# A change to a kernel

A Trainium2 kernel in raw Bass. Each change is traced through the code before it is run; then its result is given, and at the end why.

## The inputs

From the reference program:

~~~python
kernel_name = 'mk_xattn_ffn_d2_seqx_r4_552c55'
~~~

The reference program's inputs, by name, type and shape:

~~~text
x: float32 [4, 512, 256]
ctx_1024: float32 [4, 1601, 256]
mask_BxSxS2_bk1: bool [4, 512, 1601]
L0_xattn_W_kv: float32 [256, 512]
L0_xattn_b_kv: float32 [512]
L0_xattn_W_q: float32 [256, 256]
L0_xattn_b_q: float32 [256]
L0_xattn_W1: float32 [256, 1024]
L0_xattn_b1: float32 [1024]
L0_xattn_W2: float32 [1024, 256]
L0_xattn_b2: float32 [256]
L0_ffn_norm_w: float32 [256]
L0_ffn_gate_w: float32 [8, 256]
L0_ffn_gate_b: float32 [8]
L0_ffn_mlp1_w: float32 [8, 512, 256]
L0_ffn_mlp1_b: float32 [8, 512]
L0_ffn_mlp2_w: float32 [8, 256, 256]
L0_ffn_mlp2_b: float32 [8, 256]
L1_xattn_Wq: float32 [256, 1024]
L1_xattn_Wk: float32 [256, 1024]
L1_xattn_Wv: float32 [256, 1024]
L1_xattn_Wo: float32 [1024, 256]
L1_xattn_bo: float32 [256]
L1_ffn_router_w: float32 [256, 64]
L1_ffn_router_b: float32 [64]
L1_ffn_w1: float32 [64, 256, 64]
L1_ffn_b1: float32 [64, 64]
L1_ffn_w2: float32 [64, 64, 256]
L1_ffn_b2: float32 [64, 256]
L1_ffn_sw1: float32 [2, 256, 512]
L1_ffn_sb1: float32 [2, 512]
L1_ffn_sw2: float32 [2, 512, 256]
L1_ffn_sb2: float32 [2, 256]
~~~

## The kernel

This version passes the check below. Parts that the changes do not touch are left out, as marked.

~~~python
from contextlib import ExitStack
import concourse.bass as bass
from concourse import mybir
F32 = mybir.dt.float32
BF16 = mybir.dt.bfloat16
F32R = mybir.dt.float32r
U8 = mybir.dt.uint8
I32 = mybir.dt.int32
U32 = mybir.dt.uint32
ACT = mybir.ActivationFunctionType
ALU = mybir.AluOpType
AX = mybir.AxisListType
P = 128
B, S, D = 4, 512, 256
S2 = 1601
KD = D // P
QT = S // P
NT = B * QT
# ... lines 19 to 32 left out
XT_N = NT // 2
NX = (XT_N * P * TOP1 + NP * (P - 1)) // P
# ... lines 35 to 62 left out
def build_program(nc, x, ctxT, ctx, mask, cols, rows, l0_wqT, l0_wkT, l0_wv, l0_w1, l0_w2, gate_wT,
                  mlp1, mlp2, mlp1_bT, mlp2_b, l1_wp, router_w, l1_w1, l1_w2, l1_b2,
                  x1_w1, x1_w2, x1_b1, out):
    with ExitStack() as ctx_all:
# ... lines 67 to 75 left out
        X = keep("X", [P, NT, D])
# ... lines 77 to 93 left out
        x_m = sb("x_m", [P, XT_N, E1], F32R)
        x_rk = sb("x_rk", [P, XT_N, E1])
        stZ.close()
        stZ, sb = arena()
        x_key = sb("x_key", [P, XT_N, E1])
# ... lines 99 to 207 left out
        x_k = [[sb(f"x_k{j}0", [P, XT_N, TOP1])[:, :, :] for j in range(3)]]
# ... lines 209 to 242 left out
        x_w = [sb("x_w0", [P, XT_N, E1])]
# ... lines 244 to 263 left out
        x_k.append([sb(f"x_k{j}1", [P, XT_N, TOP1])[:, :, :] for j in range(3)])
# ... lines 265 to 275 left out
        x_w.append(sb("x_w1", [P, XT_N, E1]))
# ... lines 277 to 284 left out
        memD = dict(w1r=d_w1r, w2r=d_w2r, w1=d_w1, w2=d_w2, hf=d_hf, h=d_h)
# ... lines 286 to 437 left out
        def ln_dve(dve, s, after=None, batches=range(B)):
# ... lines 439 to 445 left out
        def ln_pe(pe, s, after=None, batches=range(B)):
# ... lines 447 to 451 left out
        def ln_act(act, s, after=None, batches=range(B)):
# ... lines 453 to 944 left out
        def high_hidden(eng, F, mem, u, b, m, KTH, ready, source_unit=None):
            eng.wait_ge(ready, (u if source_unit is None else source_unit) * KTH + m + 1)
            wait_past(eng, F["y"], u - 1)
            if eng is nc.scalar:
                i = eng.activation(mem["h"][b % 2][0][:, m, :], mem["hf"][:, m, :], ACT.Copy)
            else:
                i = eng.tensor_copy(mem["h"][b % 2][0][:, m, :], mem["hf"][:, m, :])
            i.then_inc(F["h_hi"], 1)
# ... lines 953 to 1133 left out
        def mb_pe(pe):
# ... lines 1135 to 1246 left out
            def second(q):
                w = e_w2[:, bass.ds(expert[q], 1), :, :]
                pe.wait_ge(SP_["ht_out"], q + 1)
                pe.wait_ge(BR["pre"], q + 1)
                for k in range(KD):
                    last = pe.matmul(PS[:, 4 + q % 2, 0:D], e_ht[q % 2][:, k, :], w[:, 0, k, :], start=False,
                                     stop=k == KD - 1, skip_group_check=True)
                last.then_inc(SP_["y"], 1)
# ... lines 1255 to 1286 left out
            for q in range(GR * NB):
# ... lines 1288 to 1293 left out
                second(q)
                tick(q)
        def mb_act(act):
# ... lines 1297 to 1379 left out
            for m in range(4):
                m_gelu(act, 7, (m,))
                if m:
                    high_hidden(act, M, memM, 7, 7, m - 1, 4, M["act"])
            high_hidden(act, M, memM, 7, 7, 3, 4, M["act"])
# ... lines 1385 to 1430 left out
        def mb_pool(pool):
# ... lines 1432 to 1436 left out
            def high(v, ms=range(4)):
                for m in ms:
                    high_hidden(pool, M, memM, v, v, m, 4, M["act"])
# ... lines 1440 to 1464 left out
        def mb_dve(dve):
# ... lines 1466 to 1473 left out
            def low(v, ms=range(4)):
                for m in ms:
                    low_hidden(dve, M, memM, v, v, m, 4)
# ... lines 1477 to 1616 left out
                    if q == (11, 12, 13, 14)[b]:
                        routed(b)
                for k, part in enumerate([(0, 0, 2), (0, 2, 4), (0, 4, 6), (0, 6, 8)]):
                    if q == 28 + k:
                        combine(dve, 0, range(*part[1:]))
                if q == 32:
                    ln_stats(dve, 2, 0)
                if q == 33:
                    ln_aggregate(dve, 2, 0)
                    ln_variance(dve, 2, 0)
                    combine(dve, 1, range(0, 1))
                if q == 34:
                    combine(dve, 1, range(1, 3))
                if q == 35:
                    ln_scale(dve, 2, 0)
                if q == 36:
                    combine(dve, 1, range(3, 5))
                if q == 37:
                    combine(dve, 1, range(5, 7))
                if q == 38:
                    combine(dve, 1, range(7, 8))
                    ln_low(dve, 2, 0, 0, 6)
                if q == 39:
                    ln_low(dve, 2, 0, 1, 7)
                if q == 40:
                    ln_stats(dve, 2, 1)
                if q == 41:
                    ln_aggregate(dve, 2, 1)
                    ln_variance(dve, 2, 1)
                if q == 45:
                    ln_scale(dve, 2, 1)
            low(1)
            mask_flag_dve(dve)
            dve.wait_ge(BR["w_hi"], 1)
            dve.tensor_tensor(b_gate[1][:, :, :], b_gate_raw[:, :, :], b_gate[0][:, :, :].bitcast(F32),
                              ALU.subtract).then_inc(BR["w_lo"], 1)
            low(2)
            dve.wait_ge(flag_sum, 8)
            dve.tensor_scalar(flag[0:1, :], PS[0:1, 6, 0:1], 1.0, None, ALU.min).then_inc(flag_sum, 1)
            for b in range(2):
                m_add(b)
                moments(b)
                weighted(b)
                normalised_twice(b)
                low(2 * b + 3, (0, 1))
                turned_low(b)
                low(2 * b + 3, (2, 3))
                low(2 * b + 4, (0, 1))
                two_greatest(b)
                their_places(b)
                ownership(b)
                if b == 0:
                    low(4, (2, 3))
            running_counts(0)
            block_counts(0)
            slots(0)
            owners(0)
            low(6, (2, 3))
            m_add(2)
            moments(2)
            table(0)
            weighted(2)
            low(7, (0, 1))
            normalised_twice(2)
            low(7, (2, 3))
            turned_low(2)
            m_add(3)
            moments(3)
            weighted(3)
            two_greatest(2)
            normalised_twice(3)
            swiglu(0)
            swiglu(1)
            back_out(0)
            for q in range(GR * NB):
                if q + 2 < GR * NB:
                    swiglu(q + 2)
                if q + 1 < GR * NB:
                    back_out(q + 1)
                tick(q)
# ... lines 1697 to 1703 stand in the diff
            "piece", "out", "top", "at", "keys", "wk", "staged", "fill0", "fill1", "scat00", "scat01", "scat10", "scat11")}
        XR |= {"const": (A["qp"], 8), "zero": (A["nb"], 16), "rw_in": (M["w_in"], 64), "rw_hi": (M["w1_hi"], 2),
               "rw_lo": (M["w_lo"], 4), "nm": (A["qp_lo"], 8), "exp": (A["u_hi"], 16), "w": (A["u_lo"], 16),
               "m": (A["o_lo"], 8), "own": (A["csum"], 20), "plan": (A["ctx_lo"], 8), "own_of": (A["nat_lo"], 16),
               "rank": (A["w_lo"], 4), "pos": (A["w_hi"], 2)}
        XT = {"tab": (A["w_in"], 32), "zin0": (A["wv_in"], 32), "zin1": (A["ctxT_in"], 64), "zin2": (A["nat_in"], 128),
              "t": (A["s"], 16), "zt": (A["t_out_act"], 64), "w1c": (A["qp_hi"], 8), "z": (A["u"], 16), "silu": (A["exp"], 32),
              "h": (A["t_out_dve"], 64), "y": (A["ut"], 16), "y_out": (A["norm"], 16), "sum": (A["own"], 64),
              "stored0": (SP_["stored0"], 192), "stored1": (SP_["stored1"], 192), "stored2": (SP_["stored2"], 176),
              "stored3": (SP_["stored3"], 176), "rows0": (SP_["moved0"], 768), "rows1": (SP_["moved1"], 256),
              "rows2": (XR["scat00"][0], 4 * TOP1 * 16), "rows3": (XR["scat01"][0], 4 * TOP1 * 16),
              "b2_in": (SP_["b_in"], 48), "b1_in": (SP_["w_in"], 256), "one": (A["pad"], 4), "wt": (A["o"], 8),
              "wt_out": (A["o_hi"], 8)}
        def wait_from(eng, later, value):
            if value > 0:
                eng.wait_ge(later[0], later[1] + value)
        PIECES = 7
        PL_N, OWN_N = 11, 11
        FIELD = (NP - 1).bit_length()
        BIG23 = float(1 << 23)
        def d_first_sync(sp):
            for g in range(2):
                wait_from(sp, XR[f"fill{g}"], FILLS * 16)
            wait_from(sp, XR["wk"], 1)
            sp.dma_start(memD["w1r"][:, :, :], l1_w1[0].rearrange("(k p) n -> p k n", p=P)).then_inc(DM["w_in"], 16)
            sp.dma_start(memD["w2r"][:, :, :], l1_w2[0].rearrange("(k p) n -> p k n", p=P)).then_inc(DM["w_in"], 16)
        def d_first_pool(pool):
            pool.wait_ge(DM["w_in"], 32)
            pool.tensor_copy(memD["w1"][0][0][:, :, :], memD["w1r"][:, :, :]).then_inc(DM["w1_hi"], 1)
            pool.tensor_copy(memD["w2"][0][0][:, :, :], memD["w2r"][:, :, :]).then_inc(DM["w2_hi"], 1)
        def d_first_low(dve, layer):
            dve.wait_ge(DM[f"w{layer}_hi"], 1)
            dve.tensor_tensor(memD[f"w{layer}"][0][1][:, :, :], memD[f"w{layer}r"][:, :, :],
                              memD[f"w{layer}"][0][0][:, :, :].bitcast(F32), ALU.subtract).then_inc(DM["w_lo"], 1)
        def x_fill(sp, g, part):
            if g == 0 and part == 0:
                wait_from(sp, XR["zero"], 1)
            n0, n1 = part * 12, min(part * 12 + 12, NX)
            sp.dma_start(zs2[g][n0 * P:n1 * P].rearrange("(n p) d -> p n d", p=P),
                         x_zero[:, :].unsqueeze(1).to_broadcast([P, n1 - n0, D])).then_inc(XR[f"fill{g}"][0], 16)
        FILLS = -(-NX // 12)
        def x_router_sync(sp):
            sp.dma_start(x_rw_raw[:, :, :], router_w.rearrange("(k p) e -> p k e", p=P)).then_inc(XR["rw_in"][0], 16)
        def x_b1_sync(sp):
            sp.dma_start(x_b1[:, :], x1_b1).then_inc(XT["b1_in"][0], 16)
        def x_zero_pool(pool):
            pool.memset(x_zero[:, :], 0.0).then_inc(XR["zero"][0], 1)
        CONSTS = 16
        def x_constants(pool):
            H = P // 2
            pool.memset(x_one, 1.0).then_inc(XR["const"][0], 1)
            pool.memset(x_sign[:, 0:H], 1.0).then_inc(XR["const"][0], 1)
            pool.memset(x_sign[:, H:P], -1.0).then_inc(XR["const"][0], 1)
            pool.memset(x_c[:, :, :], 0.0).then_inc(XR["const"][0], 1)
            pool.iota(x_iw[:, :], [[1, P]], base=0, channel_multiplier=0).then_inc(XR["const"][0], 1)
            pool.iota(x_ic[:, :], [[0, 1]], base=0, channel_multiplier=1).then_inc(XR["const"][0], 1)
            wait_from(pool, XR["const"], 6)
            pool.affine_select(out=x_upper, in_=x_one, compare_op=ALU.is_gt, fill=0.0,
                               base=0, pattern=[[1, P]], channel_multiplier=-1).then_inc(XR["const"][0], 1)
            pool.tensor_copy(x_ones[:, :], x_one).then_inc(XR["const"][0], 1)
            pool.tensor_copy(x_siota[:, :], x_iw[:, :]).then_inc(XR["const"][0], 1)
            pool.tensor_copy(x_col[:, 0:1], x_ic[:, :]).then_inc(XR["const"][0], 1)
            wait_from(pool, XR["const"], 10)
            pool.tensor_copy(x_n[:, :], x_siota[:, 0:NP]).then_inc(XR["const"][0], 1)
            pool.tensor_scalar(x_ctab[:, :], x_siota[:, 0:E1], 2.0, float(P), ALU.mult, ALU.add).then_inc(XR["const"][0], 1)
            pool.tensor_copy(x_tri[:, :], x_upper).then_inc(XR["const"][0], 1)
            pool.tensor_scalar(x_col[:, 1:2], x_col[:, 0:1], float(H), -1.0, ALU.is_ge, ALU.mult).then_inc(XR["const"][0], 1)
            wait_from(pool, XR["const"], 14)
            pool.tensor_scalar(x_col[:, 2:3], x_col[:, 1:2], 2.0, 1.0, ALU.mult, ALU.add).then_inc(XR["const"][0], 1)
            wait_from(pool, XR["const"], 15)
            pool.tensor_scalar(x_siota[:, :], x_siota[:, :], x_col[:, 2:3], x_col[:, 1:2], ALU.mult, ALU.add
                               ).then_inc(XR["const"][0], 1)
            wait_from(pool, XR["const"], 16)
        def x_router_act(act):
            wait_from(act, XR["rw_in"], 16)
            act.activation(x_rw[0][:, :, :], x_rw_raw[:, :, :], ACT.Copy).then_inc(XR["rw_hi"][0], 1)
        def x_router_dve(dve):
            wait_from(dve, XR["rw_hi"], 1)
            dve.tensor_tensor(x_rw[1][:, :, :], x_rw_raw[:, :, :], x_rw[0][:, :, :].bitcast(F32),
                              ALU.subtract).then_inc(XR["rw_lo"][0], 1)
# ... lines 1784 to 1866 left out
        def x_ranks(pe, g, bank):
            wait_from(pe, XR["out"], g * PIECES + 4)
            wait_from(pe, XR["m"], 2 * g + 2)
            x_ranks_of(pe, range(QT, XT_N), PS[:, bank, 0:QT * E1])
            for j in range(XT_N):
                last = pe.matmul(PS[:, bank, QT * E1:(QT + 1) * E1], x_ones[:, :], x_m[:, j, :], start=j == 0,
                                 stop=j == XT_N - 1)
# ... lines 1874 to 1899 left out
        def x_positions(dve, g):
            wait_from(dve, XR["plan"], g * PL_N + PL_N)
            wait_from(dve, XR["rank"], 2 * g + 2)
            dve.tensor_tensor(x_rk[:, :, :], x_rk[:, :, :],
                              x_st[:, :, :].rearrange("p n s -> p (n s)").unsqueeze(1).to_broadcast([P, XT_N, E1]), ALU.add
# ... lines 1905 to 1907 left out
        def x_places(dve, g):
            wait_from(dve, XR["pos"], 2 * g + 2)
            for i in range(XT_N):
                dve.max(x_top[g][:, i, :], x_rk[:, i, :]).then_inc(XR["top"][0], 1)
            wait_from(dve, XR["top"], (g + 1) * XT_N)
# ... lines 1913 to 1961 left out
        def x_keys(dve, g, part):
            n = g * KEYS_N
            full = [P, XT_N, E1]
# ... lines 1965 to 1969 left out
            if part == 1:
# ... lines 1971 to 1973 left out
                for i in range(XT_N):
# ... lines 1975 to 1977 left out
            if part == 3:
                wait_from(dve, XR["keys"], n + 10)
                for i in range(XT_N):
# ... lines 1981 to 1991 left out
            if part == 7:
                wait_from(dve, XR["keys"], n + 22)
                for i in range(XT_N):
# ... lines 1995 to 2002 left out
        def x_scatter(pool, g, between=None):
            wait_from(pool, XR["at"], g + 1)
            wait_from(pool, XR[f"fill{g}"], FILLS * 16)
            for i in range(XT_N):
                n = g * XT_N + i
# ... lines 2008 to 2017 left out
        def x_all_scattered(eng, g):
            for i in range(2):
                wait_from(eng, XR[f"scat{g}{i}"], XT_N // 2 * TOP1 * 16)
# ... lines 2021 to 2023 left out
        def x_rows(n):
            g, i = n // XT_N, n % XT_N
            return xt_rows[g][i % len(xt_rows[g])]
        def x_rows_in(n):
            g, i = n // XT_N, n % XT_N
            if g == 0:
                return XT[f"rows{i % 2}"], (i // 2 + 1) * TOP1 * 16
            return XT[f"rows{i % 4}"], ((XT_N // 2 if i % 4 < 2 else 0) + i // 4 + 1) * TOP1 * 16
        def x_gather(pool, g):
            x_stored(pool, (g + 1) * NX)
            for i in range(XT_N):
                n = g * XT_N + i
# ... lines 2036 to 2041 left out
        def x_sum(dve, n, k):
            g, i = n // XT_N, n % XT_N
# ... lines 2044 to 2049 left out
        def d_hidden(pe, u, ms=range(4)):
            g, b = u // B, u % B
            if b == 0:
                pe.wait_ge(DM["w_lo"], g * 2 + 1 if u == 0 else g * 2 + 2)
            if g == 0:
                pe.wait_ge(LN["lo"], (3 * B + b) * 2 + 2)
            if u == FIRST:
                wait_from(pe, XT["zt"], GXN)
                wait_from(pe, XT["silu"], GXN)
            for m in ms:
                wait_past(pe, DM["act"], (u - 1) * 4 + m + 1)
                for k in range(KD):
                    last = split_matmul(pe, PS[:, m, :], [w[:, k, m * P:(m + 1) * P] for w in memD["w1"][g % 2]],
                                        [ZT[:, b, h, k, :] for h in range(2)], k == 0, k == KD - 1)
                last.then_inc(DM["h"], 1)
        def d_silu(act, u, ms=range(4)):
            b1 = COLS["l1_b1"][0] + u // B * 4
            if u == FIRST:
                wait_from(act, XT["sum"], XT_N * TOP1)
            for m in ms:
                act.wait_ge(DM["h"], u * 4 + m + 1)
                wait_past(act, DM["h_lo"], (u - 1) * 4 + m + 1)
                act.activation(memD["hf"][:, m, :], PS[:, m, :], ACT.Silu,
                               bias=C[:, b1 + m:b1 + m + 1]).then_inc(DM["act"], 1)
# ... lines 2074 to 2082 left out
        def d_sync(sp):
# ... lines 2084 to 2090 left out
            def load_chunk(c):
# ... lines 2092 to 2094 left out
                if c < 3:
                    sp.wait_ge(DM["y"], 1)
# ... lines 2097 to 2103 left out
            sp.wait_ge(DM["w_lo"], 2)
            sp.dma_start(memD["w1r"][:, :, :], l1_w1[1].rearrange("(k p) n -> p k n", p=P)).then_inc(DM["w_in"], 16)
            sp.dma_start(memD["w2r"][:, :, :], l1_w2[1].rearrange("(k p) n -> p k n", p=P)).then_inc(DM["w_in"], 16)
            for q in range(GXN):
                c, n = chunk_at(q)
                if n == 0 and c >= 1 and c + 2 < 2 * NXC:
                    load_chunk(c + 2)
                wait_from(sp, XT["y_out"], q + 1)
                sp.dma_start(ys2[q // NX][q % NX * P:(q % NX + 1) * P], xt_y[q % NYX][:, :]).then_inc(XT[f"stored{q % NYX}"][0], 16)
            wait_from(sp, XT["y"], GXN)
            sp.dma_start(d_b2[:, :], l1_b2).then_inc(XT["b2_in"][0], 16)
        def d_pe(pe):
            def second(u, tiles=range(QT)):
                g, b = u // B, u % B
                if tiles[0] == 0:
                    pe.wait_ge(DM["h_lo"], u * 4 + 4)
                    if u == 0:
                        pe.wait_ge(DM["w_lo"], 2)
                    if u == FIRST:
                        wait_from(pe, XT["y_out"], GXN)
                    wait_past(pe, x_done[3], u * 2)
                    if g == ES - 1:
                        wait_from(pe, XT["one"], B)
                        wait_from(pe, XT["wt_out"], b + 1)
                        wait_from(pe, XT["b2_in"], 16)
                for i in tiles:
                    o = PS[:, 4 + i // 2, (i % 2) * D:(i % 2 + 1) * D]
                    for k in range(4):
                        last = split_matmul(pe, o, [h[:, k, i * P:(i + 1) * P] for h in memD["h"][b % 2]],
                                            [w[:, k, :] for w in memD["w2"][g % 2]], k == 0, k == 3 and g < ES - 1)
                    if g == ES - 1:
                        last = pe.matmul(o, d_wT[b][:, i * P:(i + 1) * P], d_b2[:, :], start=False, stop=True)
                if tiles[-1] == QT - 1:
                    last.then_inc(DM["y"], 1)
            def turn_weights(b):
                wait_from(pe, XR["w"], b + 1)
                wait_from(pe, XT["wt_out"], b)
                wait_from(pe, XR["out"], 2 * PIECES)
                for i in range(QT):
                    last = pe.transpose(PS[0:E1, 6, i * P:(i + 1) * P], x_w[b // 2][:, b % 2 * QT + i, :], ident[:, :])
                last.then_inc(XT["wt"][0], 1)
            def turned(q):
                c, n = chunk_at(q)
                if q == 0:
                    pe.wait_ge(DM["act"], FIRST * 4)
                if n == 0:
                    wait_from(pe, XT[f"zin{c % 3}"], (c // 3 + 1) * 16)
                if q < 3:
                    wait_from(pe, XT["zt"], q - 1)
                for k in range(KD):
                    last = pe.transpose(PS[:, q % 2, k * P:(k + 1) * P], xt_z[c % 3][:, n, k * P:(k + 1) * P], ident[:, :])
                last.then_inc(XT["t"][0], 1)
            def first(q):
                wait_from(pe, XT["w1c"], q + 1)
                if q < 3:
                    wait_from(pe, XT["zt"], q + 1)
                if q == 2:
                    wait_from(pe, XT["silu"], 1)
                for k in range(KD):
                    last = pe.matmul(PS[:, 2 + q % 2, 0:P], xt_w1c[q % 3][:, k, :], xt_zt[q % 4][:, k, :], start=k == 0,
                                     stop=k == KD - 1)
                last.then_inc(XT["z"][0], 1)
            pair = {}
            def owner(q):
                g, n = q // NX, q % NX
                if n == 0:
                    wait_from(pe, XR["out"], g * PIECES + 6)
                if n % 4 == 0:
                    four = four_pairs(pe, x_of[g][0:1, n // 4:n // 4 + 1])
                    for j in range(4):
                        pair[q + j] = four[j]
            def second_of(q):
                if q < 2:
                    wait_from(pe, XT["h"], q + 1)
                    pe.wait_ge(x_done[3], FIRST * 2)
                else:
                    wait_from(pe, XT["y_out"], q - 1)
                pe.matmul(PS[:, 4 + q % 2, 0:D], xt_h[q % 3][:, :], xt_w2[:, bass.ds(pair[q], 1), :].squeeze(1), start=True,
                          stop=True).then_inc(XT["y"][0], 1)
            def tick(q):
                if q == 2:
                    x_ranks(pe, 1, 6)
                if q == 14:
# ... lines 2187 to 2193 stand in the diff
            for j in range(2):
                ln_turn(pe, 3, B - 1, j, 7, freed=1)
# ... lines 2196 to 2204 stand in the diff
                turned(q)
            for q in range(2):
                owner(q)
                first(q)
            for q in range(GXN):
                if q + 3 < GXN:
                    turned(q + 3)
                if q + 2 < GXN:
                    owner(q + 2)
                    first(q + 2)
                second_of(q)
                tick(q)
            d_hidden(pe, FIRST)
            for u in range(FIRST, DU):
                if u + 1 < DU:
                    d_hidden(pe, u + 1)
                if u < FIRST + B:
                    turn_weights(u - FIRST)
                second(u)
        def d_act(act):
            def split(g):
                act.wait_ge(DM["w_in"], g * 32 + 32)
                wait_from(act, XT["y"], GXN)
                act.activation(memD["w1"][g][0][:, :, :], memD["w1r"][:, :, :], ACT.Copy).then_inc(DM["w1_hi"], 1)
                act.activation(memD["w2"][g][0][:, :, :], memD["w2r"][:, :, :], ACT.Copy).then_inc(DM["w2_hi"], 1)
            def weights_out(b):
                wait_from(act, XT["wt"], b + 1)
                act.activation(d_wT[b][0:E1, :], PS[0:E1, 6, :], ACT.Copy).then_inc(XT["wt_out"][0], 1)
            def turned(q):
                wait_from(act, XT["t"], q + 1)
                if q == 0:
                    act.wait_ge(DM["y"], 1)
                act.activation(xt_zt[q % 4][:, :, :], PS[:, q % 2, 0:D].rearrange("p (k t) -> p k t", k=KD), ACT.Copy
                               ).then_inc(XT["zt"][0], 1)
            pair = {}
            def weights_of(q):
                g, n = q // NX, q % NX
                if n == 0:
                    wait_from(act, XR["out"], g * PIECES + 6)
                if q == 0:
                    wait_from(act, XT["tab"], 64)
                    act.wait_ge(DM["h_lo"], FIRST * 4)
                if n % 4 == 0:
                    four = four_pairs(act, x_of[g][0:1, n // 4:n // 4 + 1])
                    for j in range(4):
                        pair[q + j] = four[j]
                act.activation(xt_w1c[q % 3][:, :, :], xt_w1[:, bass.ds(pair[q], 1), :, :].squeeze(1), ACT.Copy
                               ).then_inc(XT["w1c"][0], 1)
            def silu(q):
                g, n = q // NX, q % NX
                if n == 0:
                    wait_from(act, XR["out"], g * PIECES + 7)
                if q == 0:
                    act.wait_ge(DM["y"], FIRST)
                wait_from(act, XT["z"], q + 1)
# ... lines 2260 to 2266 stand in the diff
            x_exponentials(act, 2)
            x_logits_out(act, 3, 6)
            x_exponentials(act, 3)
            for q in range(3):
                weights_of(q)
            for q in range(3):
                turned(q)
            for q in range(2):
                silu(q)
            for q in range(GXN):
                if q + 3 < GXN:
                    turned(q + 3)
                    weights_of(q + 3)
                if q + 2 < GXN:
                    silu(q + 2)
            split(1)
            for u in range(FIRST, DU):
                for m in range(4):
                    d_silu(act, u, (m,))
                    high_hidden(act, DM, memD, u, u, m, 4, DM["act"])
                if u < FIRST + B:
                    weights_out(u - FIRST)
        def d_pool(pool):
# ... lines 2290 to 2297 stand in the diff
        def d_dve(dve):
            def add_second(u):
                b = u % B
                dve.wait_ge(DM["y"], u + 1)
                if u >= FIRST:
                    wait_from(dve, XR["staged"], 2 * XT_N)
                if u >= B:
                    dve.wait_ge(x_done[3], (u - B) * 2 + 2)
                if u == DU - 2:
                    wait_from(dve, XT["sum"], (XT_N + 4) * TOP1)
                for h in range(2):
                    xs = X[:, b * QT + 2 * h:b * QT + 2 * h + 2, :]
                    dve.tensor_tensor(xs, PS[:, 4 + h, :].rearrange("p (t d) -> p t d", t=2), xs,
                                      ALU.add).then_inc(x_done[3], 1)
            def low(u):
                for m in range(4):
                    low_hidden(dve, DM, memD, u, u, m, 4)
            def split(g):
                for layer in (1, 2):
                    dve.wait_ge(DM[f"w{layer}_hi"], g + 1)
                    dve.tensor_tensor(memD[f"w{layer}"][g][1][:, :, :], memD[f"w{layer}r"][:, :, :],
                                      memD[f"w{layer}"][g][0][:, :, :].bitcast(F32), ALU.subtract).then_inc(DM["w_lo"], 1)
            def mask(q):
                g, n = q // NX, q % NX
                wait_from(dve, XT["silu"], q + 1)
                if n == 0:
                    wait_from(dve, XR["out"], g * PIECES + 7)
                dve.scalar_tensor_tensor(xt_h[q % 3][:, :], x_siota[:, :], x_thr[g][:, n:n + 1], xt_s[q % 3][:, :],
                                         ALU.is_lt, ALU.mult).then_inc(XT["h"][0], 1)
            def out_of(q):
                wait_from(dve, XT["y"], q + 1)
                if q == 0:
                    dve.wait_ge(DM["y"], FIRST)
                wait_from(dve, XT[f"stored{q % NYX}"], 16 * (q // NYX))
                dve.tensor_copy(xt_y[q % NYX][:, :], PS[:, 4 + q % 2, 0:D]).then_inc(XT["y_out"][0], 1)
            def tick(q):
                if q == 0:
                    x_marked(dve, 3)
                    x_members(dve, 3, B - 1)
                if q == 2:
                    x_ranks_in(dve, 1, 6)
                    x_starts(dve, 1)
                if q == 3:
                    x_positions(dve, 1)
                    x_places(dve, 1)
                if q == 8:
                    x_weights(dve, 3)
                if q == 10:
                    x_owners(dve, 1)
                if q == 14:
                    x_tables_in(dve, 1, 6)
                if q == 18:
                    x_biases_in(dve, 1, 6)
                if 20 <= q < 20 + 2 * KEY_PARTS and q % 2 == 0:
                    x_keys(dve, 1, (q - 20) // 2)
                at = q - NX - 15
                if 0 <= at < 10 * XT_N and at % 10 < TOP1:
                    x_sum(dve, at // 10, at % 10)
# ... lines 2356 to 2362 stand in the diff
            x_greatest(dve, 2)
            add_second(0)
            x_probabilities(dve, 2)
            x_greatest_eight(dve, 2)
# ... lines 2367 to 2373 stand in the diff
            x_greatest_eight(dve, 3)
            for q in range(2):
                mask(q)
            for q in range(GXN):
                if q + 2 < GXN:
                    mask(q + 2)
                out_of(q)
                tick(q)
            for b in range(B):
                wait_from(dve, XT["y"], GXN)
                dve.memset(d_wT[b][E1:E1 + ES, :], 1.0).then_inc(XT["one"][0], 1)
            split(1)
            for u in range(FIRST, DU):
                low(u)
                if u > FIRST:
                    add_second(u - 1)
                n = XT_N + u - FIRST - 1
                if n >= XT_N and n < XT_N + 4:
                    dve.wait_ge(x_done[3], 2 * u)
                    for k in range(TOP1):
                        x_sum(dve, n, k)
            add_second(DU - 1)
            dve.wait_ge(x_done[3], 2 * DU)
            for n in range(XT_N + 4, 2 * XT_N):
                for k in range(TOP1):
                    x_sum(dve, n, k)
        bo_added = sem("c_bo_added")
        def add_bo(pool, b):
            pool.wait_ge(LN["z"], (2 * B + b + 1) * QT)
            pool.tensor_tensor(X[:, b * QT:(b + 1) * QT, :], X[:, b * QT:(b + 1) * QT, :],
                               row("bo").unsqueeze(1).to_broadcast([P, QT, D]), ALU.add).then_inc(bo_added, 1)
        WQ, WK, WV, WO = 0, KD, 2 * KD, 3 * KD
        def chunks(m):
            return [(c, min(512, m["nkp"] - c)) for c in range(0, m["nkp"], 512)]
        def tile_groups(m):
            n = len(m["kt"])
            return [(t, min(4, n - t)) for t in range(0, n, 4)]
        def v_groups(m):
            return tile_groups(m)
        def c_sync(sp, m, F, fast=False):
            if fast:
                for b in range(B):
                    sp.dma_start(c_mu[:, b * QT:(b + 1) * QT, :],
                                 mask[b, :, W0:S2].rearrange("(i p) s -> p i s", p=P)).then_inc(F["mask_in"], 16)
                for b in range(B):
                    wait_past(sp, F["ctx_lo"], b)
                    sp.dma_start(c_cr[:, :, :], ctxT[b, :, W0:S2].rearrange("(k p) s -> p k s", p=P)
                                 ).then_inc(F["ctx_in"], 16)
            def head_pair(pair):
                wait_past(sp, F["w_lo"], pair)
                sp.dma_start(m["wr"][:, :, :], l1_wp[pair]).then_inc(F["w_in"], 16)
                if not fast:
                    def batch(b):
                        it = pair * B + b
                        wait_past(sp, F["ctx_lo"], it)
                        settle(sp)
                        wait_past(sp, F["min"], it * 8)
                        sp.dma_start(g_cr[:, :, :], ctxT[b].rearrange("(k p) s -> p k s", p=P)).then_inc(F["ctx_in"], 16)
                        sp.dma_start(g_mu[:, :, :], mask[b].rearrange("(i p) s -> p i s", p=P)).then_inc(F["mask_in"], 16)
                    each(sp, B, batch, isinstance(pair, int))
            each(sp, PAIRS, head_pair)
        def over_units(eng, fast, start, unit):
            def head_pair(pair):
                start(pair)
                if fast:
                    for b in range(B):
                        unit(pair * B + b, b)
                else:
                    def batch(b):
                        unit(pair * B + b, b)
                    each(eng, B, batch, isinstance(pair, int))
            each(eng, PAIRS, head_pair)
        def c_pe(pe, m, F, fast=False):
            nb = m["sbufs"]
            TB = 2 if fast else 6
            tg, ngr = tile_groups(m), len(tile_groups(m))
            sall = PS[:, 0:4, :].rearrange("p a c -> p (a c)")
            wait_blocks(pe, 2)
            def start(pair):
                pe.wait_ge(F["w_lo"], pair + 1)
                settle(pe)
                if fast:
                    pe.wait_ge(F["ctx_lo"], B)
            def unit(it, b):
                zb = [ZT[:, bass.ds(b, 1), h, :, :] for h in range(2)]
                cc = [c[:, b, :, :] for c in c_c] if fast else g_c
                if not fast:
                    pe.wait_ge(F["ctx_lo"], it + 1)
                wait_past(pe, F["x"], it * 2)
                for k in range(KD):
                    last = split_matmul(pe, PS[:, 4, :], [w[:, WQ + k, :] for w in m["w"]], [z[:, 0, k, :] for z in zb],
                                        k == 0, k == KD - 1)
                last.then_inc(F["q"], 1)
                nch = len(chunks(m))
                for n, (c0, cw) in enumerate(chunks(m)):
                    if n:
                        pe.wait_ge(F["k_lo"], it * nch + n)
                    for k in range(KD):
                        last = split_matmul(pe, PS[:, 5, 0:cw], [w[:, WK + k, :] for w in m["w"]],
                                            [c[:, k, c0:c0 + cw] for c in cc], k == 0, k == KD - 1)
# ... lines 2474 to 2812 left out
        def w_pe(pe, F):
# ... lines 2814 to 2927 left out
            for u in range(UNITS + 2):
                for i in range(QT):
# ... lines 2930 to 2954 left out
                    elif u >= UNITS - 1 and u <= UNITS:
# ... lines 2956 to 2958 left out
                        d_hidden(pe, 0, range(2) if u == UNITS - 1 else range(2, 4))
        def w_act(act, F):
# ... lines 2961 to 3016 left out
            for u in range(UNITS + 1):
                for i in range(QT):
# ... lines 3019 to 3022 left out
                    if i == 0 and u == UNITS:
                        d_silu(act, 0, range(2))
# ... lines 3025 to 3091 left out
        def w_dve(dve, F):
            def low(which, i):
                raw, into = staged(which, i)
                dve.wait_ge(F["w_hi"], SPLITS[which, i])
                dve.tensor_tensor(into[1], raw, into[0].bitcast(F32), ALU.subtract).then_inc(F["w_lo"], 1)
# ... lines 3097 to 3203 left out
            for u in range(UNITS + 2):
                for i in range(QT):
# ... lines 3206 to 3244 left out
                    if i == 0 and u < UNITS:
                        for which, j in splits_in(u - 1):
                            low(which, j)
# ... lines 3248 to 3265 left out
        def g_pe(pe, m, F):
# ... lines 3267 to 3280 left out
            d_hidden(pe, 0)
        def g_act(act, m, F):
# ... lines 3283 to 3294 left out
            d_silu(act, 0, range(2))
# ... lines 3296 to 3438 left out
~~~

## The check

Each version is built for the chip and then run in the instruction-level simulator with its race detector on. The run must end, and the outputs must be finite and agree with the reference within bounds. A version can fail by a data race, a semaphore race, a deadlock, NaN or inf, wrong values, a read of memory that it has not written, or a refusal by the build. The simulator fills memory that was never written with NaN and refuses most reads of bytes that still belong to an earlier tile.

## Change 1, to the kernel above

~~~diff
--- before.py
+++ after.py
@@ -1697,7 +1697,7 @@
         DM = ffn_sems("d", "act")
         attn_done = sem("attn_done")
         DU = ES * B
-        FIRST = 2
+        FIRST = 1
         def from_zero(name):
             return sem(name), 0
         XR = {k: from_zero("x_" + k) for k in (
@@ -2187,7 +2187,6 @@
                     x_tables(pe, 1, 6)
                 if q == 18:
                     x_biases(pe, 1, 6)
-            d_hidden(pe, 1)
             pe.wait_ge(attn_done, 1)
             x_logits(pe, 2, 6)
             second(0, range(2))
@@ -2196,9 +2195,7 @@
                 if j == 0:
                     second(0, range(2, QT))
             x_turn(pe, 2, 6)
-            second(1, range(2))
             x_logits(pe, 3, 6)
-            second(1, range(2, QT))
             x_turn(pe, 3, 6)
             wait_from(pe, XT["tab"], 64)
             for q in range(3):
@@ -2260,7 +2257,6 @@
                 act.activation(xt_s[q % 3][:, :], PS[:, 2 + q % 2, 0:P], ACT.Silu, bias=x_xb[g][:, n:n + 1]
                                ).then_inc(XT["silu"][0], 1)
             d_silu(act, 0, range(2, 4))
-            d_silu(act, 1)
             x_logits_out(act, 2, 6)
             for j in range(2):
                 ln_high(act, 3, B - 1, j, 7)
@@ -2290,8 +2286,6 @@
             for m in range(4):
                 high_hidden(pool, DM, memD, 0, 0, m, 4, DM["act"])
             ln_rstd(pool, 3, [B - 1])
-            for m in range(4):
-                high_hidden(pool, DM, memD, 1, 1, m, 4, DM["act"])
             x_scatter(pool, 1)
             for g in range(2):
                 x_gather(pool, g)
@@ -2356,7 +2350,6 @@
             ln_moments(dve, 3, [B - 1])
             low(0)
             ln_scale(dve, 3, B - 1)
-            low(1)
             for j in range(2):
                 ln_low(dve, 3, B - 1, j, 7)
             x_logits_in(dve, 2, 6)
@@ -2367,7 +2360,6 @@
             x_marked(dve, 2)
             x_members(dve, 2, B - 1)
             x_weights(dve, 2)
-            add_second(1)
             x_logits_in(dve, 3, 6)
             x_greatest(dve, 3)
             x_probabilities(dve, 3)
~~~

### Trace

1. Hunks in order.
 - `FIRST` goes from 2 to 1. It feeds waits on `DM["act"]`, `DM["h_lo"]`, `DM["y"]` and `x_done[3]`, the four engines' tail loops, and `n = XT_N + u - FIRST - 1`.
 - PE loses the early `d_hidden(pe, 1)` (banks 0-3) and both halves of `second(1)` (banks 4, 5).
 - ACT loses `d_silu(act, 1)` (`hf`).
 - Pool loses `high_hidden` for unit 1 (`h[1]`).
 - DVE loses `low(1)`, then `add_second(1)` (`X` tiles 4-7, `x_done[3]`).

2. Is unit 1 still computed exactly once? PE runs `d_hidden(pe, FIRST)`, then for u=1 `d_hidden(pe, 2)`, `turn_weights(0)` and `second(1)`. ACT's `range(FIRST, DU)` does `d_silu` and `high_hidden` for u=1. DVE does `low(1)` at u=1 and `add_second(1)` at u=2. Each stage appears once.

3. Can the counts before the expert loop be met? Unit 0 gives `act` 4, `h_lo` 4, `y` 1 and `x_done[3]` 2. PE `turned(0)` wants `FIRST * 4` = 4; `second_of` wants `x_done[3]` 2; ACT `weights_of(0)` wants `h_lo` 4; `silu(0)` and `out_of(0)` want `y` 1. All are reachable, and none now needs unit 1 early. Banks 0-3 are released by `act` 4, and banks 4-5 by `x_done[3]` 2. Closed.

4. Tail of PE and ACT. `d_hidden(1)` waits `zt` and `silu` at GXN, so banks 0-3 are drained. `second(1)` waits `y_out` GXN and `wait_past(pe, x_done[3], u * 2)`, 2, so banks 4-5 are drained. `turn_weights` covers u=1..4, b=0..3, and `g == ES - 1` units come later or want `wt_out` b+1. The call for b precedes `second` of unit b+1, so units of a second expert (u=4..7 if ES is 2) find u=4 preceded by all four turns. No cycle appears.

5. Does `add_second(1)` meet unfinished group 0 sums? The loop's `x_sum` calls write tiles 0-7 and now run before `add_second(1)`, which updates tiles 4-7. `add_second(1)` waits `DM["y"]` 2. That needs `second(1)`, hence `h_lo` 8, hence ACT's `high_hidden` for unit 1. ACT issued that after `wait_from(act, XT["sum"], XT_N * TOP1)`, so all group 0 sums are complete. Closed by that wait.

6. Now the shifted `n` on DVE. `XT_N = NT // 2` = 8.
 - Before: u=3 ran `add_second(2)`, waited `x_done[3]` 6, then summed tile 8. Tiles 9, 10, 11 followed at u=4, 5, 6. Tiles 8-11 are batch 2 (`b * QT` = 8), so the unit 2 addition preceded every such sum.
 - After: u=1 gives n=7, outside the range. u=2 runs `low(2)`, `add_second(1)`, waits `x_done[3]` 4, then sums tile 8. u=3 runs `low(3)` and `add_second(2)`, whose first operation reads and writes `X[:, 8:10, :]`.
 So the sums into tile 8 now precede `add_second(2)`.

7. Is there a wait between them? `add_second(2)` waits `dve.wait_ge(DM["y"], 3)` and `staged` 16. `u >= B` is false. The wait on `XT["sum"]` applies only at `u == DU - 2`; for ES at least 2 that is 6 or more. Does `y` 3 imply the sum? `second(2)` needs `h_lo` 12, from `low(2)`, issued before the tile 8 sum; `x_done[3]` 4, from `add_second(1)`, also before it; and PE order behind `d_hidden(3)`, which needs `act` of unit 2. None descends from the tile 8 sum. `low(3)` stands between on the queue, but `y` 3 does not await its completion.

8. Does DVE queue order close it? The Trainium skill states that the pipeline DRAIN does not make a same-engine read-after-write safe and that a semaphore is needed. It also measured one intervening DVE operation as removing the stale read, so four operations of `low(3)` would likely hide it on silicon. That is a timing observation, not an ordering for a detector. The kernel waits explicitly for this pair: `if u == DU - 2` waits `(XT_N + 4) * TOP1` sums before batch 2 is touched again, and `dve.wait_ge(x_done[3], 2 * u)` guards the reverse direction. The body of `x_sum` is partly left out; a wait there precedes its own operation, so it would not cover the last k.

9. Remaining places. Tiles 9-11 are summed after `x_done[3]` 6, which covers `add_second(2)`; `add_second(6)` with DU 8 still has its sum wait. `x_sum(8)` follows `add_second(1)`, which waited `staged` 16, so staging has read tile 8. Whether `h[1]` shares bytes with `xt_s` or `xt_y` is in left-out lines and is not used.

10. Finding: counts balance and the addition order leaves the values unchanged apart from rounding. The tile 8 sum and `add_second(2)` access the same bytes of `X` on DVE with no completion wait. This holds on every schedule, so a data race is the forecast; a pass would need the detector to accept queue order or a left-out line to order the pair.

Verdict before the run: it fails with a data race (chance of passing: 24 in 100).

### Result

The version failed with a data race.

~~~text
RaceCondition: Single-core race (core 0)
READ(X) without proper synchronization with prior op WRITE(X) which is DVE instruction #2655, but this READ is only synchronized with DVE instructions through #2654.
Prior Instruction I-16647 : DVE TensorScalarPtr wait:S[a_own]>=135 out=[dt.float32@X_set+2048:[[4096, 128], [1, 256]]] in=[dt.float32@xt_rows10_set+1792:[[2048, 128], [1, 256]], dt.float32@x_keep1_set+71:[[480, 128], [1, 1]], dt.float32@X_set+2048:[[4096, 128], [1, 256]]] op0=AluOpType.mult reverse0=False op1=AluOpType.add reverse1=False apply_transpose=False is_tensor_scalar_addr=False is_scalar_tensor_tensor=True is_tensor_tensor_scan=False negate_second_output=False  update:S[a_own]++1
Current Instruction I-16658 : DVE TensorTensor wait:S[x_staged]>=16 out=[dt.float32@X_set+2048:[[4096, 128], [1, 512]]] in=[dt.float32@PS_set+2048:[[4096, 128], [1, 512]], dt.float32@X_set+2048:[[4096, 128], [1, 512]]] op=AluOpType.add  update:S[x_done3]++1
~~~

## Trying a fix

Steps 6 and 7 found it: the WRITE waiting `a_own` 135 is tile 8's last sum (64 + 71), and the READ with `x_staged` 16 is `add_second(2)`. A repair must finish that addition first; restoring tile 8 to u=3 does, without changing `FIRST`.

~~~diff
--- before.py
+++ after.py
@@ -2380,5 +2380,5 @@
                 if u > FIRST:
                     add_second(u - 1)
-                n = XT_N + u - FIRST - 1
+                n = XT_N + u - 3
                 if n >= XT_N and n < XT_N + 4:
                     dve.wait_ge(x_done[3], 2 * u)
~~~

Tile 8 is now summed at u=3, after `add_second(2)` and the wait for `x_done[3]` 6; tiles 9 to 11 follow at u=4 to 6. `add_second(6)` keeps its wait for 96 sums, which are all issued before it. The tail sums regain their earlier places, so no count should be missed. The remaining risk is a fault in left-out lines that involves unit 1's later place and was hidden by this race. Chance of passing: 88 in 100.

The patched version passed the check.

The run confirms that placing tile 8's sums after `add_second(2)` removes the race. It does not test the order on a chip, where the patched version was not run. The patch cures the fault for the check and keeps `FIRST` 1. It gives up summing tiles 8 to 11 one unit earlier. The try says that a repair must finish `add_second(2)` first; that is too strong, since a wait for `(XT_N + 1) * TOP1` sums in `add_second(2)` would order the pair the other way round (not run).

## Why change 1 failed

The deciding rule is the message's: a DVE read needs synchronisation with the earlier DVE write, and queue order alone does not count. The Trainium skill's page on the Vector engine likewise treats a same-engine read-after-write as needing a semaphore. Before the change, `dve.wait_ge(x_done[3], 2 * u)` at u=3 protected these lines, since it put `add_second(2)` before every sum into tile 8. On a chip, `low(3)` stands between the two.

On a chip. Only the checker objects to this; by the code and the pages no harm to the result on a chip follows (not run).

The trace in hindsight. Steps 6 and 7 decided it. Step 8's point that an own-operation wait leaves the last k uncovered held in the run.

Step 1 is false in "the four engines' tail loops": `FIRST` drives three, in `d_pe`, `d_act` and `d_dve`, while `d_pool` ends with `x_gather(pool, g)`. The slip did not affect the finding.

Step 8 rested partly on the left-out bodies of `x_sum` and `low_hidden`. The patched version keeps `FIRST` 1 and passes, which supports steps 2 to 5 in the simulator and settles there the doubt of step 9 about `h[1]`.

To carry over. When a constant that marks the start of a loop changes, recompute every index derived from it, and check that a VectorE read which now follows a VectorE write of the same bytes has a semaphore wait that covers the write, or an explicit drain between the two.
